# A change to a kernel

A Trainium2 kernel in raw Bass. Each change is traced through the code before it is run; then its result is given, and at the end why.

## The inputs

From the reference program:

~~~python
kernel_name = 'mk_adaln_ffn_d4_seqx_r8_2e5187'
~~~

The reference program's inputs, by name, type and shape:

~~~text
x: float32 [64, 32, 512]
cond_128: float32 [64, 128]
fside_S_0: float32 [32]
L0_cond_weight: float32 [32, 8, 9]
L0_cond_c_weight: float32 [32, 128]
L0_ffn_base_W: float32 [512, 512]
L0_ffn_gate_W: float32 [28, 512]
L0_ffn_lora_A: float32 [28, 8, 512]
L0_ffn_lora_B: float32 [28, 512, 8]
L1_cond_W0: float32 [128, 128]
L1_cond_b0: float32 [128]
L1_cond_W1: float32 [128, 128]
L1_cond_b1: float32 [128]
L1_cond_W2: float32 [128, 8]
L1_cond_b2: float32 [8]
L1_cond_weight: float32 [8, 32, 32, 1]
L1_cond_bias_k: float32 [8, 32]
L1_ffn_w: float32 [512, 512]
L1_ffn_b: float32 [512]
L2_cond_W0: float32 [128, 128]
L2_cond_b0: float32 [128]
L2_cond_W1: float32 [128, 128]
L2_cond_b1: float32 [128]
L2_cond_W2: float32 [128, 8]
L2_cond_b2: float32 [8]
L2_cond_weight: float32 [8, 32, 32, 1]
L2_cond_bias_k: float32 [8, 32]
L2_ffn_W_gate: float16 [1792, 512]
L2_ffn_W_up: float16 [1792, 512]
L2_ffn_W_down: float16 [512, 1792]
L3_cond_W0: float32 [128, 128]
L3_cond_b0: float32 [128]
L3_cond_W1: float32 [128, 128]
L3_cond_b1: float32 [128]
L3_cond_W2: float32 [128, 8]
L3_cond_b2: float32 [8]
L3_cond_weight: float32 [8, 32, 32, 1]
L3_cond_bias_k: float32 [8, 32]
L3_ffn_gate_w: float32 [513, 3]
L3_ffn_gate_b: float32 [3]
L3_ffn_w1: float32 [3, 512, 512]
L3_ffn_b1: float32 [3, 512]
L3_ffn_w2: float32 [3, 512, 512]
L3_ffn_b2: float32 [3, 512]
~~~

## The kernel

This version passes the check below. Parts that the changes do not touch are left out, as marked.

~~~python
from contextlib import ExitStack
import concourse.bass as bass
from concourse import mybir
F32 = mybir.dt.float32
F32R = mybir.dt.float32r
I32 = mybir.dt.int32
BF16 = mybir.dt.bfloat16
U32 = mybir.dt.uint32
ALU = mybir.AluOpType
ACT = mybir.ActivationFunctionType
AX = mybir.AxisListType
P = 128
BATCH, CH, D = 64, 32, 512
BPT = P // CH
TILES = BATCH // BPT
# ... lines 16 to 18 left out
KT = D // P
TAPS, CONV_GROUPS = 9, 4
PH = 4
# ... lines 22 to 24 left out
ER = E0 * RANK
HB = ER // 2
LORA_SCALE = 2.0
MIX = 8
MIXC = 132
HID = 128
COND_LAYERS = 3
AGW = CH * CH
AGB = AGW + CH
# ... lines 34 to 39 left out
FT = D // P
VIS = int(CH * 0.3)
LAG2, HSLOTS = 2, 3
SLOTS, SINGLE, EARLY = BATCH // BPT, 14, 10
# ... lines 44 to 50 left out
class Chain:
    def __init__(self, eng, sem):
        self.eng, self.sem, self.base, self.k = eng, sem, 0, 0
    def begin(self, base):
        self.base, self.k = base, 0
    def link(self, ins):
        self.k += 1
        ins.then_inc(self.sem, 1)
        self.eng.wait_ge(self.sem, self.base + self.k)
# ... lines 60 to 64 left out
def build(nc, x_rows, x_taps, cond_t, fside, cw_t, conv_w, l0_w, l0_ga, l0_lb,
          mlp_w01, mlp_w2, mlp_b01, mlp_b2, mix_w, l1_w, l1_b,
          wg, wu, wd, gate_w, gate_w_last, gate_b, w1, b1, w2, b2, out):
    with ExitStack() as ctx:
        def sb(name, shape, dt, stack=ctx):
            return stack.enter_context(nc.sbuf_tensor(name, shape, dt))
        def sem(name):
            return ctx.enter_context(nc.semaphore(name))
# ... lines 73 to 76 left out
        aggd = nc.dram_tensor("aggd", [COND_LAYERS * BATCH, AGB], F32, kind="Internal").ap()
# ... lines 78 to 95 left out
        ones = sb("ones", [P, P], F32)
# ... lines 97 to 101 left out
        with ExitStack() as st:
            conv_raw = sb("conv_raw", [P, SHIFTS, P], F32, st)
            ga_raw = sb("ga_raw", [P, KT, ER + E0], F32, st)
            w0_raw = sb("w0_raw", [P, KT, D], F32, st)
            lb_raw = sb("lb_raw", [HB, 2, D], F32, st)
            w1_raw = sb("w1_raw", [P, KT, D], F32, st)
            wq_rows = sb("wq_rows", [P, KT, D], BF16, st)
            condt = sb("condt", [P, BATCH], F32, st)
            cw4 = sb("cw4", [P, P], F32, st)
            fs4 = sb("fs4", [P, 1], F32, st)
            mw01 = sb("mw01", [P, COND_LAYERS, 2, HID], F32, st)
# ... lines 113 to 129 stand in the diff
        wur = sb("wur", [P, MT * D], F32R)
        with ExitStack() as st:
            wda = sb("wda", [P, W1_AT + 8 * D * 2], F32R, st)
        with ExitStack() as st:
# ... lines 134 to 137 left out
        with ExitStack() as st:
# ... lines 139 to 163 left out
            gah = sb("gah", [P, KT, ER + E0], F32R, st)
            gal = sb("gal", [P, KT, ER + E0], F32R, st)
            w0h = sb("w0h", [P, KT, D], F32R, st)
            w0l = sb("w0l", [P, KT, D], F32R, st)
            lbh = sb("lbh", [HB, 2, D], F32R, st)
# ... lines 169 to 211 left out
        rt = sb("rt", [P, 200], F32)
# ... lines 213 to 221 left out
        bank = [ctx.enter_context(nc.psum_tensor(f"bank{i}", [P, 512], F32)) for i in range(8)]
        p_cv, p_tt, p_gh, p_c1, p_qt, p_y1 = bank[0], bank[1], bank[2], bank[4], bank[5], bank[6]
        p_ga, p_ht = p_gh[:, 0:ER + E0], p_gh[0:HB, 256:512]
        p_y0 = (bank[3], bank[7])
# ... lines 226 to 232 stand in the diff
        s_m1, s_g1, s_at, s_att, s_atc, s_agc = (
            sem(f"s_{n}") for n in "m1 g1 at att atc agc".split())
        s_sw, s_wqf, s_wqr, s_wqt, s_wqc = (sem(f"s_{n}") for n in "sw wqf wqr wqt wqc".split())
        ch_set = sem("ch_set")
        d_tap, d_xin, d_st1 = ([sem(f"d_{n}{i}") for i in range(2)] for n in "tap xin st1_".split())
        (s_taph, s_tapl, s_cv, s_cvs, s_tt, s_t0h, s_t0l, s_ga, s_gd, s_ge, s_hm, s_ht, s_hth, s_htl, s_base, s_y0,
         s_x1, s_x1h, s_x1l, s_x1b, s_bdf, s_bdh, s_bdl, s_cd1, s_c1, s_qb, s_qt, s_qtc, s_y1, s_yt, s_x2) = (
            sem(f"s1_{n}") for n in ("taph tapl cv cvs tt t0h t0l ga gd ge hm ht hth htl base y0 "
                                     "x1 x1h x1l x1b bdf bdh bdl cd1 c1 qb qt qtc y1 yt x2").split())
        ch_gate, ch_q = sem("ch_gate"), sem("ch_q")
        d_xc = [sem(f"d_xc{i}") for i in range(2)]
        d_bias, d_xres, d_st = sem("d_bias"), sem("d_xres"), sem("d_st")
        s_xch, s_xclp, s_xcld, s_gf, s_gh, s_gl, s_cond, s_tf, s_th, s_tld, s_tlp, s_res, s_tr2, s_te2 = (
            sem(f"s2_{n}") for n in "xch xclp xcld gf gh gl cond tf th tld tlp res tr2 te2".split())
        d_w2, d_raw = sem("d_w2"), sem("d_raw")
        d_late = [sem(f"d_late{i}") for i in range(2)]
        s_w3, s_w4 = sem("s_w3"), sem("s_w4")
        s_gate, s_up, s_sil, s_hf, s_hh, s_hl, s_down = (sem(f"s2_{n}") for n in "gate up sil hf hh hl down".split())
        d_b1, d_b2, d_tsd, d_gsd = (sem(f"d3_{n}") for n in "b1 b2 tsd gsd".split())
        d_gb, d_out = ([sem(f"d3_{n}{i}") for i in range(2)] for n in "gb out".split())
        d_gt, d_gg = [sem(f"d3_gt{i}") for i in range(3)], [sem(f"d3_gg{i}") for i in range(4)]
        (s_k, s_x3h, s_x3l, s_c3, s_te, s_lg, s_rsum, s_dd, s_ee, s_miss, s_gates, s_cls, s_clsd, s_ranks,
         s_hot, s_perm, s_idx) = (sem(f"r_{n}") for n in ("k x3h x3l c3 te lg rsum dd ee miss gates cls clsd ranks "
                                                         "hot perm idx").split())
        (s_xt, s_xth, s_xtl, s_pre, s_s1, s_f1, s_f2, s_hw, s_tr, s_hth3, s_htl3, s_dn, s_out) = (
            sem(f"s3_{n}") for n in "xt xth xtl pre s1 f1 f2 hw tr hth htl dn out".split())
        d_end, s_prod = sem("d3_end"), sem("s3_prod")
        ch_rt, ch_b, ch_xb = sem("ch_rt"), sem("ch_b"), sem("ch_xb")
        block = ctx.enter_context(nc.Block())
        @block.sync
        def _(sp):
# ... lines 264 to 273 left out
                sp.dma_start(xd[t], xo[:, t % 2]).then_inc(d_st1[t % 2], 16)
            load_tap(0)
            sp.dma_start(condt[:], cond_t).then_inc(d_cond, 16)
# ... lines 277 to 283 stand in the diff
            load_xin(0)
            sp.dma_start(w1_raw[:], l1_w).then_inc(d_w1, 16)
# ... lines 286 to 291 stand in the diff
                sp.wait_ge(s_agc, 3 * (l + 1))
                sp.dma_start(aggd[l * BATCH:(l + 1) * BATCH, :], aggs[:, l]).then_inc(d_agg, 16)
            def tables(l):
                sp.wait_ge(d_agg, 16 * (l + 1))
                mixed = aggd[l * BATCH:(l + 1) * BATCH, :].rearrange("(t b) n -> b t n", b=BPT)
                for b in range(BPT):
                    rows = slice(CH * b, CH * (b + 1))
                    dst = ag1[rows] if l == 0 else ag23[rows, (l - 1) * TILES:l * TILES]
                    sp.dma_start(dst, mixed[b, :, 0:AGW].rearrange("t (i o) -> i t o", i=CH)).then_inc(d_tab, 16)
                for b in range(BPT):
                    rows = slice(CH * b, CH * (b + 1))
                    sp.dma_start(bcol23[rows, (l - 1) * TILES:l * TILES] if l else bcol1[rows],
                                 mixed[b, :, AGW:AGB].rearrange("t o -> o t"),
# ... lines 305 to 316 left out
            def load_bias():
                sp.dma_start(bias23[:].rearrange("p (b o) -> p b o", o=CH),
                             aggd[BATCH:GT * BPT + BATCH, AGW:AGB].partition_broadcast(P)).then_inc(d_bias, 16)
# ... lines 320 to 389 left out
            rows = [sp.value_load(idx[CH * q:CH * q + 1, SLOTS - 1:SLOTS], min_val=0, max_val=(BATCH - 1) * CH) for q in (0, 1)]
# ... lines 391 to 393 left out
            for q, at in zip((0, 1), rows):
                sp.dma_start(out.rearrange("t p d -> (t p) d")[bass.ds(at, CH), :],
                             ob[CH * q:CH * (q + 1), (SLOTS - 1) % 2]).then_inc(d_end, 16)
            sp.wait_ge(d_end, 16 * BPT)
        @block.gpsimd
        def _(pool):
            nc.gpsimd.memset(ident[:], 0.0).then_inc(s_const, 1)
            nc.gpsimd.memset(mask4[:], 1.0).then_inc(s_const, 1)
            nc.gpsimd.memset(first[:], 0.0).then_inc(s_const, 1)
            nc.gpsimd.memset(ones[:], 1.0).then_inc(s_const, 1)
            nc.gpsimd.iota(iota[:], [[1, E0]], base=0, channel_multiplier=0,
                           allow_small_or_imprecise_dtypes=True).then_inc(s_const, 1)
            pool.wait_ge(s_const, 5)
            nc.gpsimd.affine_select(out=ident[:], in_=ident[:], compare_op=ALU.not_equal, fill=1.0, base=0,
                                    pattern=[[-1, P]], channel_multiplier=1).then_inc(s_const, 1)
            nc.gpsimd.affine_select(out=mask4[:], in_=mask4[:], compare_op=ALU.is_ge, fill=0.0, base=0,
                                    pattern=[[-CH, BPT]], channel_multiplier=1).then_inc(s_const, 1)
            nc.gpsimd.affine_select(out=first[:].rearrange("p (b c) -> p b c", c=CH),
                                    in_=first[:].rearrange("p (b c) -> p b c", c=CH), compare_op=ALU.not_equal,
                                    fill=1.0, base=0, pattern=[[-CH, BPT], [0, CH]], channel_multiplier=1).then_inc(s_const, 1)
# ... lines 414 to 420 stand in the diff
                        dst[:, n].rearrange("p (b o) -> p b o", b=BPT),
                        table[:, n:n + 1, :].to_broadcast([P, BPT, CH]),
                        mask4[:].unsqueeze(2).to_broadcast([P, BPT, CH]), ALU.mult)
                return ins
            def tap_lo(t):
                pool.wait_ge(s_taph, t + 1)
                nc.gpsimd.tensor_tensor(tapl[:], tap[:, t % 2], taph[:].bitcast(F32), ALU.subtract).then_inc(s_tapl, 1)
            def x1_lo(t):
                pool.wait_ge(s_x1h, t + 1)
                nc.gpsimd.tensor_tensor(x1l[:], x1[:], x1h[:].bitcast(F32), ALU.subtract).then_inc(s_x1l, 1)
            def diag_lo(t):
                pool.wait_ge(s_bdh, t + 1)
                nc.gpsimd.tensor_tensor(bd1l[:, t % 2], bd1f[:, t % 2], bd1h[:, t % 2].bitcast(F32),
                                        ALU.subtract).then_inc(s_bdl, 1)
# ... lines 435 to 456 left out
            def diag_rest(n):
                pool.wait_ge(s_gh, n + 1)
                nc.gpsimd.tensor_tensor(bdl[:], bdf[:], bdh[:].bitcast(F32), ALU.subtract).then_inc(s_gl, 1)
            def x_lo(c, j):
                pool.wait_ge(s_xch, c * GT + j + 1)
                nc.gpsimd.tensor_tensor(xcl[:, j % 2], xc[:, j % 2], xch[:, j % 2].bitcast(F32), ALU.subtract).then_inc(s_xclp, 1)
            def t_lo():
                for kt in (0, 2):
                    pool.wait_ge(s_th, kt + 1)
                    nc.gpsimd.tensor_tensor(tl[:, kt], tf[:, kt], th[:, kt].bitcast(F32), ALU.subtract).then_inc(s_tlp, 1)
            W2_COLS = KT * M2 // W2_CHUNKS
            def load_w2(q, matrices):
                cols = slice(q * W2_COLS, (q + 1) * W2_COLS)
                for dst, src in matrices:
                    pool.dma_start(dst[:, cols], src[:, cols]).then_inc(d_w2, 16)
            def step(t):
                x1_lo(t - 1)
                diag_lo(t - 1)
                if t + 2 < TILES:
                    tap_lo(t + 2)
# ... lines 477 to 486 left out
                if t == 2:
                    pool.wait_ge(d_agg, 16 * COND_LAYERS)
                    pool.wait_ge(s_wqt, 4)
                    pool.wait_ge(s_w0l, KT)
                    pool.wait_ge(s_gas, 2)
                    pool.wait_ge(s_lbs, 2)
                    pool.wait_ge(s_atc, 1)
# ... lines 494 to 511 stand in the diff
                nc.gpsimd.tensor_scalar(w1_raw[:, k], w1_raw[:, k], wsc[:, 2, k:k + 1], MAGIC, ALU.mult, ALU.add).then_inc(s_wqf, 1)
            x1_lo(0)
            diag_tile(0)
            diag_lo(0)
            tap_lo(3)
# ... lines 517 to 526 left out
            def split3(e):
                at = W1_AT + e * 8 * D
                for half in range(2):
                    done = 8 * e + 4 * half
                    if done:
                        pool.wait_ge(s_w3, done)
# ... lines 533 to 537 left out
                    for k in range(2):
                        hi = slice(at + (2 * half + k) * D, at + (2 * half + k + 1) * D)
                        lo = slice(hi.start + KT * D, hi.stop + KT * D)
                        pool.wait_ge(s_w3, done + k + 1)
                        nc.gpsimd.tensor_tensor(wda[:, lo], raw3[:, k], wda[:, hi].bitcast(F32), ALU.subtract).then_inc(s_w3, 1)
            LATE_W = ([("w2", n) for n in range(6)] + [x for k in range(KT) for x in (("w2", 6 + k), ("w1", k))]
                      + [("w2", 10), ("w2", 11)])
            def late_load(n):
                kind, k = LATE_W[n]
                src = w2[:, k // FT, k % FT] if kind == "w2" else w1[:, 2, k]
                pool.dma_start(raw3[:, n % 2], src).then_inc(d_late[n % 2], 16)
            def late_split(n):
# ... lines 550 to 559 left out
                nc.gpsimd.tensor_tensor(lo, raw3[:, n % 2], hi.bitcast(F32), ALU.subtract).then_inc(s_w4, 1)
# ... lines 561 to 563 left out
            def constants():
# ... lines 565 to 578 left out
                def blocks(m, op, base, step, channel):
                    view = m[:].rearrange("p (b c) -> p b c", c=CH)
                    return nc.gpsimd.affine_select(out=view, in_=view, compare_op=op, fill=0.0, base=base,
                                                   pattern=[[step, BPT], [0, CH]], channel_multiplier=channel).then_inc(s_k, 1)
                blocks(mvis, ALU.is_ge, 0, -CH, 1)
                blocks(mtxt, ALU.is_ge, -VIS, -CH, 1)
                nc.gpsimd.affine_select(out=selw[:, 60:64], in_=selw[:, 60:64], compare_op=ALU.not_equal, fill=1.0, base=0,
                                        pattern=[[-CH, BPT]], channel_multiplier=1).then_inc(s_k, 1)
                nc.gpsimd.affine_select(out=low[:], in_=low[:], compare_op=ALU.is_ge, fill=0.0, base=-1,
                                        pattern=[[1, BATCH]], channel_multiplier=-1).then_inc(s_k, 1)
# ... lines 589 to 591 left out
            def x3_lo(c, j):
                pool.wait_ge(s_x3h, c * GT + j + 1)
                nc.gpsimd.tensor_tensor(xcl[:, j % 2], xres[:, j], xch[:, j % 2].bitcast(F32), ALU.subtract).then_inc(s_x3l, 1)
# ... lines 595 to 688 left out
        def _(act):
# ... lines 690 to 694 left out
            def tap_hi(t):
                act.wait_ge(d_tap[t % 2], 16 * (t // 2 + 1))
                if t >= 1:
                    act.wait_ge(s_cv, t)
                nc.scalar.activation(taph[:], tap[:, t % 2], ACT.Copy).then_inc(s_taph, 1)
            def conv_out(t):
                act.wait_ge(s_cv, t + 1)
                if t >= 1:
                    act.wait_ge(s_tt, t)
                for b in range(BPT):
                    ins = nc.scalar.activation(cvf[:, b], p_cv[:, b * P:(b + 1) * P], ACT.Identity,
                                               bias=biasb[:, t * BPT + b:t * BPT + b + 1])
                ins.then_inc(s_cvs, 1)
            def t0_hi(t):
                act.wait_ge(s_tt, t + 1)
                if t >= 1:
                    act.wait_ge(s_base, t)
                nc.scalar.activation(t0h[:].rearrange("p a n -> p (a n)"), p_tt[:], ACT.Copy).then_inc(s_t0h, 1)
# ... lines 713 to 735 stand in the diff
            def mixed(l):
                act.wait_ge(s_att, l + 2)
                for src, c0, c1_ in ((bank[5], 0, 3), (bank[6], 3, 6), (bank[4], 6, 8)):
                    nc.scalar.activation(aggs[:, l, c0 * MIXC:c1_ * MIXC], src[0:BATCH, 0:(c1_ - c0) * MIXC], ACT.Copy).then_inc(s_agc, 1)
            def x1_hi(t):
# ... lines 741 to 743 left out
                nc.scalar.activation(x1h[:], x1[:], ACT.Copy).then_inc(s_x1h, 1)
            def diag_hi1(t):
# ... lines 746 to 748 left out
                nc.scalar.activation(bd1h[:, t % 2], bd1f[:, t % 2], ACT.Copy).then_inc(s_bdh, 1)
            def gate_exp(t):
                act.wait_ge(s_gd, t + 1)
                nc.scalar.activation(gs[:, 4:5], gs[:, 3:4], ACT.Exp).then_inc(s_ge, 1)
            def integers_t(t):
# ... lines 754 to 756 left out
                nc.scalar.activation(qt[:].rearrange("p a n -> p (a n)"), p_qt[:].bitcast(BF16)[:, 0:D],
                                     ACT.Copy).then_inc(s_qtc, 1)
            def hidden_hi(t):
# ... lines 760 to 762 left out
                nc.scalar.activation(hts[:, 0].rearrange("p b n -> p (b n)"), p_ht, ACT.Copy).then_inc(s_hth, 1)
# ... lines 764 to 770 left out
            def x_hi(c, j, k, wait_cond=True):
# ... lines 772 to 774 left out
                nc.scalar.activation(xch[:, j % 2], xc[:, j % 2], ACT.Copy).then_inc(s_xch, 1)
            def diag_hi(n):
                act.wait_ge(s_gf, n + 1)
                nc.scalar.activation(bdh[:], bdf[:], ACT.Copy).then_inc(s_gh, 1)
            def t_hi():
                for kt in range(KT):
                    act.wait_ge(s_tf, kt + 1)
                    nc.scalar.activation(th[:, kt], tf[:, kt], ACT.Copy).then_inc(s_th, 1)
            def t_hi_p(c):
                for kt in range(KT):
                    act.wait_ge(s_tr2, (c - 1) * KT + kt + 1)
                    nc.scalar.activation(th[:, kt], p_pre[kt][:], ACT.Copy).then_inc(s_th, 1)
# ... lines 787 to 797 left out
            def step(t):
                x1_hi(t - 1)
                diag_hi1(t - 1)
                gate_exp(t)
                if t + 1 < TILES:
                    conv_out(t + 1)
                if t + 2 < TILES:
                    tap_hi(t + 2)
# ... lines 806 to 812 left out
                if t + 1 < TILES:
                    t0_hi(t + 1)
                if t < TILES - 1:
# ... lines 816 to 841 stand in the diff
            conv_out(2)
            mixed(2)
            tap_hi(3)
            t0_hi(2)
# ... lines 846 to 857 left out
            def x3_hi(c, j):
# ... lines 859 to 863 left out
                nc.scalar.activation(xch[:, j % 2], xres[:, j], ACT.Copy).then_inc(s_x3h, 1)
            def x3_last_hi(k):
# ... lines 866 to 868 left out
                nc.scalar.activation(xlh[:], xres[:, GT - 1 - k], ACT.Copy).then_inc(s_x3h, 1)
# ... lines 870 to 880 left out
            def route_exp(c):
                act.wait_ge(s_dd, c + 1)
                nc.scalar.activation(rt[:, EE:EE + 8], rt[:, DD:DD + 8], ACT.Exp).then_inc(s_ee, 1)
# ... lines 884 to 889 left out
            for s in range(GROUPS):
                c = s - 1
                for m in range(MT):
# ... lines 893 to 903 left out
                    nc.scalar.activation(hh[:, m % HSLOTS], hf[:, m % 2], ACT.Copy).then_inc(s_hh, 1)
# ... lines 905 to 925 left out
            def tokens_hi(t):
# ... lines 927 to 929 left out
                nc.scalar.activation(xch[:, t % 2], bank[3][:], ACT.Copy).then_inc(s_xth, 1)
            def hidden3_hi(p):
# ... lines 932 to 934 left out
                nc.scalar.activation(hth[:, p % 2], bank[7 - p % 2][:], ACT.Copy).then_inc(s_hth3, 1)
            def functions(p):
# ... lines 937 to 942 left out
                if kind in "AB1":
                    nc.scalar.activation(f2[:, p % 2], s1[:, p % 2], ACT.Gelu).then_inc(s_f2, 1)
            def bias_products(t):
# ... lines 946 to 950 left out
                if t < SINGLE:
                    act.wait_ge(s_idx, 1 if t < EARLY else 2)
                    lacks = flags(act.value_load(meta[0:1, t:t + 1], min_val=0, max_val=2))
                    rows_ = [b2c[:, bass.ds(lacks[0] * D, D)], b2c[:, bass.ds(2 * D - lacks[1] * D, D)]]
                    gates = (GF, GS)
                else:
                    rows_, gates = [b2c[:, e * D:(e + 1) * D] for e in range(E3)], (A0, G1, G2)
                if t:
                    act.wait_ge(ch_xb, BIAS_SUMS[t])
                for dst, src, g in zip(prods, rows_, gates):
                    nc.scalar.activation(dst, src, ACT.Copy, scale=xgg[:, t % 4, g:g + 1]).then_inc(s_prod, 1)
# ... lines 962 to 985 left out
            rows = [act.value_load(idx[CH * q:CH * q + 1, SLOTS - 1:SLOTS], min_val=0, max_val=(BATCH - 1) * CH) for q in (2, 3)]
# ... lines 987 to 989 left out
            for q, at in zip((2, 3), rows):
                act.dma_start(out.rearrange("t p d -> (t p) d")[bass.ds(at, CH), :],
                              ob[CH * q:CH * (q + 1), (SLOTS - 1) % 2]).then_inc(d_end, 16)
            act.wait_ge(d_end, 16 * BPT)
        @block.vector
        def _(dve):
# ... lines 996 to 1001 stand in the diff
            v.tensor_tensor(gal[:], ga_raw[:], gah[:].bitcast(F32), ALU.subtract).then_inc(s_gas, 1)
            def t0_lo(t):
# ... lines 1004 to 1011 stand in the diff
            def softmax_one():
                dve.wait_ge(s_m1, 2 * COND_LAYERS + 2)
                dve.wait_ge(d_mlp, 64)
                logits = bank[4][0:BATCH, 0:COND_LAYERS * MIX].rearrange("p (l k) -> p l k", k=MIX)
                chain.link(v.tensor_tensor(att[:], logits, mb2[:], ALU.add))
                chain.link(v.tensor_reduce(attm[:, 0, :], att[:], AX.X, ALU.max))
                v.tensor_tensor(att[:], att[:], rows(0), ALU.subtract).then_inc(s_at, 1)
            def softmax_two():
                dve.wait_ge(s_g1, 2 * COND_LAYERS + 2)
# ... lines 1021 to 1031 stand in the diff
                dve.wait_ge(ch_gate, t * GATE_LINKS + k)
            def quant_done(t, k):
                dve.wait_ge(ch_q, t * QUANT_LINKS + k)
            def row_sum_0(t):
# ... lines 1036 to 1042 left out
            def absmax(t):
                dve.wait_ge(s_c1, t + 1)
                v.tensor_reduce(sx[:, 0:1], c1[:], AX.X, ALU.max, apply_absolute_value=True).then_inc(ch_q, 1)
# ... lines 1046 to 1051 left out
            def rounded(t):
                quant_done(t, 3)
                v.tensor_scalar(c1[:], c1[:], sx[:, 2:3], MAGIC, ALU.mult, ALU.add).then_inc(ch_q, 1)
            def integers(t):
# ... lines 1056 to 1058 left out
                v.tensor_scalar(qb[:], c1[:], MAGIC, QMAX, ALU.subtract, ALU.min).then_inc(s_qb, 1)
# ... lines 1060 to 1065 left out
            def hidden_lo(t):
                dve.wait_ge(s_hth, t + 1)
                v.tensor_tensor(hts[:, 1].rearrange("p b n -> p (b n)"), p_ht,
                                hts[:, 0].rearrange("p b n -> p (b n)").bitcast(F32), ALU.subtract).then_inc(s_htl, 1)
            def gating(t, q):
# ... lines 1071 to 1079 left out
                v.tensor_tensor(gs[:, 3:4], mx8[:, 1:2], mx8[:, 0:1], ALU.subtract).then_inc(s_gd, 1)
# ... lines 1081 to 1087 left out
            def gated(t):
# ... lines 1089 to 1102 left out
                v.tensor_tensor(hm[:].rearrange("p (e r) -> p e r", r=RANK),
                                p_ga[:, 0:ER].rearrange("p (e r) -> p e r", r=RANK),
                                g0[:, 2].unsqueeze(2).to_broadcast([P, E0, RANK]), ALU.mult).then_inc(s_hm, 1)
            def weight_scales():
                dve.wait_ge(d_w1, 16)
                chain.link(v.tensor_reduce(wsc[:, 0, :], w1_raw[:], AX.X, ALU.max, apply_absolute_value=True))
                chain.link(v.tensor_scalar(wsc[:, 1, :], wsc[:, 0, :], 1.0 / QMAX, QEPS, ALU.mult, ALU.max))
# ... lines 1110 to 1124 left out
                        v.tensor_copy(wq[:, k], bank[6 - k // 2][:].bitcast(BF16)[:, (k % 2) * D:(k % 2 + 1) * D]).then_inc(s_wqc, 1)
                if t >= 2:
                    scaled_back(t - 2)
            def weight_integers():
# ... lines 1129 to 1146 stand in the diff
            def quantised(t):
                absmax(t)
                scale(t)
                inverse(t)
                rounded(t)
                integers(t)
            def x_lo(c, tiles=(2, 3)):
                for j in tiles:
                    dve.wait_ge(s_xch, c * GT + j + 1)
                    v.tensor_tensor(xcl[:, j % 2], xc[:, j % 2], xch[:, j % 2].bitcast(F32), ALU.subtract).then_inc(s_xcld, 1)
            def t_rows():
                dve.wait_ge(s_cond, GT)
                dve.wait_ge(d_bias, 16)
                def lo(kt):
                    dve.wait_ge(s_th, kt + 1)
                    v.tensor_tensor(tl[:, kt], tf[:, kt], th[:, kt].bitcast(F32), ALU.subtract).then_inc(s_tld, 1)
# ... lines 1163 to 1167 left out
            def t_lo_p(c):
                for kt in range(KT):
                    dve.wait_ge(s_th, c * KT + kt + 1)
                    v.tensor_tensor(tl[:, kt], p_pre[kt][:], th[:, kt].bitcast(F32), ALU.subtract).then_inc(s_tld, 1)
            def residual(c, done, value):
                dve.wait_ge(done, value)
# ... lines 1174 to 1191 left out
            def logits(c, k, experts=range(E3)):
# ... lines 1193 to 1200 left out
                if E3 - 1 in experts:
                    v.tensor_reduce(rt[:, ABS + j:ABS + j + 1], tf[:, j], AX.X, ALU.add, apply_absolute_value=True).then_inc(s_lg, 1)
# ... lines 1203 to 1214 left out
            def others(c):
# ... lines 1216 to 1222 left out
                v.tensor_tensor(rt[:, DD:DD + 8].rearrange("p (q j) -> p q j", q=2),
                                rt[:, TMP + 36:TMP + 44].rearrange("p (q j) -> p q j", q=2),
                                col(TMP + 28).unsqueeze(1).to_broadcast([P, 2, GT]), ALU.subtract).then_inc(s_dd, 1)
                a0, b0, c0 = (col(LL + 12 + GT * e) for e in range(E3))
# ... lines 1227 to 1309 left out
            def indices(ph):
# ... lines 1311 to 1313 left out
                part = idf[:, 0, 0:n * BPT].rearrange("p (t q) -> p t q", q=BPT)
# ... lines 1315 to 1365 left out
            def hidden3_lo(p):
                dve.wait_ge(s_hth3, p + 1)
                v.tensor_tensor(htl[:, p % 2], bank[7 - p % 2][:], hth[:, p % 2].bitcast(F32), ALU.subtract).then_inc(s_htl3, 1)
# ... lines 1369 to 1444 left out
        def _(pe):
            mm = nc.tensor.matmul
            def conv(t):
                pe.wait_ge(s_tapl, t + 1)
                if t >= 1:
                    pe.wait_ge(s_cvs, t)
                n = 0
                for s in range(SHIFTS):
                    for w, x in parts((cvh[:, s], cvl[:, s]), (taph[:, :, s:s + P], tapl[:, :, s:s + P])):
                        last = mm(p_cv[:].rearrange("p (b n) -> p b n", b=BPT), w, x, start=(n == 0), stop=(n == 3 * SHIFTS - 1))
                        n += 1
                last.then_inc(s_cv, 1)
            def positions(t):
                pe.wait_ge(s_cvs, t + 1)
                if t >= 1:
                    pe.wait_ge(s_t0l, t)
                both = p_tt[:].rearrange("p (a b c) -> p a b c", a=PH, b=BPT)
                for b in range(BPT):
                    last = nc.tensor.transpose(both[:, :, b], cvf[:, b], ident[:])
                last.then_inc(s_tt, 1)
            def keep_busy(n):
# ... lines 1466 to 1486 stand in the diff
                    last = mm(bank[4][0:BATCH, l * MIX:(l + 1) * MIX], hid2[:, l], mw2[:, l], start=True, stop=True)
                last.then_inc(s_m1, 1)
# ... lines 1489 to 1505 stand in the diff
                for k in range(PH):
                    if ready:
                        pe.wait_ge(ready, k + 1)
                    for x, w in ((t0h, weights[0]), (t0h, weights[1]), (t0l, weights[0])):
                        last = mm(dst, x[:, k], w[:, k, :], start=(n == 0), stop=(stop and n == 3 * PH - 1),
# ... lines 1511 to 1513 left out
            def router(t):
                pe.wait_ge(s_t0l, t + 1)
                if t == 0:
                    pe.wait_ge(s_gas, 2)
                else:
                    pe.wait_ge(s_htl, t)
                features(p_ga, (gah, gal), True).then_inc(s_ga, 1)
            def base(t):
                if t >= 2:
                    pe.wait_ge(s_x1, t - 1)
                features(p_y0[t % 2][:], (w0h, w0l), False, None if t else s_w0l).then_inc(s_base, 1)
            def hidden(t):
                pe.wait_ge(s_hm, t + 1)
                if t >= 1:
                    pe.wait_ge(s_htl, t)
                for b in range(2):
                    last = nc.tensor.transpose(p_ht[:, b * P:(b + 1) * P], hm[:, b * HB:(b + 1) * HB], ident[:])
                last.then_inc(s_ht, 1)
            def lora(t):
                pe.wait_ge(s_htl, t + 1)
                if t == 0:
                    pe.wait_ge(s_lbs, 2)
                for b in range(2):
                    for n, (x, w) in enumerate(parts((hts[:, 0, b], hts[:, 1, b]), (lbh[:, b], lbl[:, b]))):
                        last = mm(p_y0[t % 2][:], x, w, start=False, stop=(b == 1 and n == 2), skip_group_check=True)
                last.then_inc(s_y0, 1)
# ... lines 1540 to 1558 left out
            def linear1(t):
# ... lines 1560 to 1562 left out
                for k in range(KT):
                    last = mm(p_y1[:], qt[:, k], wq[:, k], start=(k == 0), stop=(k == KT - 1))
                last.then_inc(s_y1, 1)
            def weights_t():
                pe.wait_ge(s_wqr, KT)
                pe.wait_ge(s_agc, 9)
                for k in range(KT):
                    for o in range(KT):
                        last = nc.tensor.transpose(bank[6 - k // 2][:].bitcast(BF16)[:, (k % 2) * D + o * P:(k % 2) * D + (o + 1) * P],
                                                   wq_rows[:, o, k * P:(k + 1) * P], identb[:])
# ... lines 1573 to 1580 stand in the diff
                    conv(t + 1)
                if t == 1:
                    mixed(2)
# ... lines 1584 to 1595 stand in the diff
                if t == 1:
                    weights_t()
# ... lines 1598 to 1604 stand in the diff
                for j in tiles:
                    if j < 2:
                        pe.wait_ge(s_xclp, j + 1)
                    else:
                        pe.wait_ge(s_xcld, j - 1)
                    for kt in (0, 1, 3, 2):
                        if j == 0 and kt == 2 and last_tile:
                            pe.wait_ge(s_htl, TILES)
                        cols = slice(kt * P, (kt + 1) * P)
                        xp = (xch[:, j % 2, cols], xcl[:, j % 2, cols])
                        for n, (x, w) in enumerate(parts(xp, (bdh[:, j], bdl[:, j]))):
                            last = mm(p_pre[kt][:, j * P:(j + 1) * P], x, w, start=(n == 0), stop=(n == 2))
# ... lines 1617 to 1683 left out
            def router_sums(c):
# ... lines 1685 to 1688 left out
                mm(ps[:, 32:44], first[:], rt[:, LL:LL + 12], start=True, stop=True).then_inc(s_rsum, 1)
# ... lines 1690 to 1850 left out
def kernel(**inputs):
# ... lines 1852 to 1866 left out
    for s in range(PH):
        for j in range(SHIFTS):
            for p in range(PH):
                if 0 <= PH * j + s - p < TAPS:
                    for g in range(CONV_GROUPS):
                        o = slice(g * gc, (g + 1) * gc)
                        conv_w[s, o, j, p, o] = w[o, :, PH * j + s - p].T
    lora_a = v["L0_ffn_lora_A"].reshape(ER, D)
    names = [f"L{l}_cond_" for l in (1, 2, 3)]
    host = {
        "x_rows": v["x"].reshape(TILES, P, D),
        "x_taps": x_taps,
        "cond_t": v["cond_128"].T,
        "fside": _np.tile(v["fside_S_0"], PH).reshape(P, 1),
        "cw_t": _np.tile(v["L0_cond_c_weight"].T, (1, PH)),
        "conv_w": conv_w.reshape(P, SHIFTS, P),
        "l0_w": v["L0_ffn_base_W"].reshape(D, P, PH).transpose(1, 2, 0),
        "l0_ga": _np.concatenate([lora_a, v["L0_ffn_gate_W"]]).reshape(ER + E0, P, PH).transpose(1, 2, 0),
        "l0_lb": v["L0_ffn_lora_B"].transpose(0, 2, 1).reshape(2, HB, D).transpose(1, 0, 2),
        "mlp_w01": _np.stack([_np.stack([v[n + "W0"], v[n + "W1"]], 1) for n in names], 1),
        "mlp_w2": _np.stack([v[n + "W2"] for n in names], 1),
        "mlp_b01": _np.stack([_np.stack([v[n + "b0"], v[n + "b1"]], 1) for n in names], 1),
        "mlp_b2": _np.stack([v[n + "b2"] for n in names]),
# ... lines 1890 to 1896 stand in the diff
        "wu": by_unit(v["L2_ffn_W_up"]),
        "wd": tiled(v["L2_ffn_W_down"].T).reshape(P, MT * D),
        "gate_w": v["L3_ffn_gate_w"][:D].T,
        "gate_w_last": v["L3_ffn_gate_w"][D],
        "gate_b": v["L3_ffn_gate_b"],
        "w1": v["L3_ffn_w1"].reshape(E3, KT, P, D).transpose(2, 0, 1, 3),
        "b1": v["L3_ffn_b1"],
# ... lines 1904 to 1909 stand in the diff
        a = _np.ascontiguousarray(host[name])
        arrays[f"in_{name}_dram"] = a
        args.append(nc.dram_tensor(f"in_{name}_dram", a.shape, _mybir.dt.from_np(a.dtype), kind="ExternalInput").ap())
# ... lines 1913 to 1915 left out
    return r.results[0]["out_0_dram"].reshape(BATCH, CH, D)
~~~

## The check

Each version is built for the chip and then run in the instruction-level simulator with its race detector on. The run must end, and the outputs must be finite and agree with the reference within bounds. A version can fail by a data race, a semaphore race, a deadlock, NaN or inf, wrong values, a read of memory that it has not written, or a refusal by the build. The simulator fills memory that was never written with NaN and refuses most reads of bytes that still belong to an earlier tile. The race detector takes semaphore waits and drains, with what follows from them, as order. Queue order serves between TensorE's matmuls and transposes, except in the row-tile case below; on another engine it does not order a compute instruction's write after an earlier compute instruction's read, whatever the distance. It also counts as data races, when nothing orders them, two engines on one PSUM bank and 32-partition quadrant, reads included; two matmuls from different row tiles of one tiling mode into one bank and quadrant; and two Pool instructions in which different Q7 cores both read or both write the same 16 partitions, the cores being counted from each operand's start partition. A wait on an engine's compute instruction covers its earlier compute instructions. Most reads of SBUF or PSUM bytes last written under another tensor's name are refused, padding included.

## Change 1, to the kernel above

~~~diff
--- before.py
+++ after.py
@@ -113,17 +113,18 @@
             mw2 = sb("mw2", [P, COND_LAYERS, MIX], F32, st)
             mb01 = sb("mb01", [P, COND_LAYERS, 2], F32, st)
             mb2 = sb("mb2", [BATCH, COND_LAYERS, MIX], F32, st)
-            mixr = sb("mixr", [BATCH, COND_LAYERS, MIXC], F32, st)
-            mixh = sb("mixh", [BATCH, COND_LAYERS, MIXC], F32R, st)
-            mixl = sb("mixl", [BATCH, COND_LAYERS, MIXC], F32R, st)
-            mix3 = sb("mix3", [3 * MIX, AGB // MIXC, COND_LAYERS, MIXC], F32R, st)
+            mixr = sb("mixr", [3 * CH, COND_LAYERS, 3 * MIXC], F32, st)
+            mixh = sb("mixh", [3 * CH, COND_LAYERS, 3 * MIXC], F32R, st)
+            mix3 = sb("mix3", [3 * CH, COND_LAYERS, 3 * MIXC], F32R, st)
+            minus = sb("minus", [3 * CH, 3 * MIX], F32, st)
+            minus1 = sb("minus1", [3 * CH, 1], F32, st)
             hid1 = sb("hid1", [P, COND_LAYERS, BATCH], F32, st)
             hid2 = sb("hid2", [P, COND_LAYERS, BATCH], F32, st)
             att = sb("att", [BATCH, COND_LAYERS, MIX], F32, st)
             atte = sb("atte", [BATCH, COND_LAYERS, MIX], F32, st)
             attm = sb("attm", [BATCH, 3, COND_LAYERS], F32, st)
-            att3 = sb("att3", [BATCH, COND_LAYERS, 3, MIX], F32R, st)
-            attt = sb("attt", [3 * MIX, COND_LAYERS, BATCH], F32R, st)
+            att3 = sb("att3", [BATCH, COND_LAYERS, 3, CH], F32R, st)
+            attt = sb("attt", [3 * CH, COND_LAYERS, BATCH], F32R, st)
             aggs = sb("aggs", [BATCH, COND_LAYERS, AGB], F32, st)
             wsc = sb("wsc", [P, 3, KT], F32, st)
         wgr = sb("wgr", [P, MT * D], F32R)
@@ -226,7 +227,7 @@
         p_acc, p_pre = bank[4:8], bank[0:4]
         d_cond, d_mlp, d_mix, d_conv, d_ga, d_w0, d_lb, d_w1, d_l3 = (
             sem(f"d_{n}") for n in "cond mlp mix conv ga w0 lb w1 l3".split())
-        s_mix, d_mst = sem("s_mix"), sem("d_mst")
+        s_mix, s_w0p = sem("s_mix"), sem("s_w0p")
         d_sw, d_swb, d_agg, d_tab, d_b1b = (sem(f"d_{n}") for n in "sw swb agg tab b1b".split())
         s_const, s_junk = sem("s_const"), sem("s_junk")
         s_cvw, s_gas, s_w0s, s_w0l, s_lbs = (sem(f"s_{n}") for n in "cvw gas w0s w0l lbs".split())
@@ -277,7 +278,7 @@
             sp.dma_start(cw4[:], cw_t).then_inc(d_cond, 16)
             sp.dma_start(fs4[:], fside).then_inc(d_cond, 16)
             sp.dma_start(ga_raw[:], l0_ga).then_inc(d_ga, 16)
-            sp.dma_start(mixr[:], mix_w).then_inc(d_mix, 16)
+            sp.dma_start(mixr[:, 0], mix_w[:, 0]).then_inc(d_mix, 16)
             sp.dma_start(w0_raw[:], l0_w).then_inc(d_w0, 16)
             load_tap(1)
             sp.dma_start(lb_raw[:], l0_lb).then_inc(d_lb, 16)
@@ -286,6 +287,8 @@
             load_xin(1)
             sp.dma_start(b1b[:], l1_b.partition_broadcast(P)).then_inc(d_b1b, 16)
             load_tap(2)
+            sp.wait_ge(d_mix, 16)
+            sp.dma_start(mixr[:, 1:], mix_w[:, 1:]).then_inc(d_mix, 16)
             sp.dma_start(gwb[:], gate_w_last.partition_broadcast(P)).then_inc(d_l3, 16)
             sp.dma_start(gbb[:], gate_b.partition_broadcast(P)).then_inc(d_l3, 16)
             def store_agg(l):
@@ -414,7 +417,11 @@
             pool.wait_ge(s_const, 8)
             nc.gpsimd.affine_select(out=mask4[:], in_=mask4[:], compare_op=ALU.is_ge, fill=0.0, base=CH - 1,
                                     pattern=[[CH, BPT]], channel_multiplier=-1).then_inc(s_const, 1)
-            pool.wait_ge(s_const, 9)
+            nc.gpsimd.memset(minus[:], 0.0).then_inc(s_const, 1)
+            pool.wait_ge(s_const, 10)
+            nc.gpsimd.affine_select(out=minus[:].rearrange("p (g k) -> p g k", k=MIX),
+                                    in_=minus[:].rearrange("p (g k) -> p g k", k=MIX), compare_op=ALU.not_equal,
+                                    fill=-1.0, base=-MIX, pattern=[[-CH, 3], [-1, MIX]], channel_multiplier=1).then_inc(s_const, 1)
             def block_diag(dst, table):
                 for n in range(dst.shape[1]):
                     ins = nc.gpsimd.tensor_tensor(
@@ -494,18 +501,20 @@
                 load_w2((t - 2) // 2, ((wgr, wg), (wur, wu)) if t % 2 else ((wda, wd),))
                 x_after_1(t - 2)
             tap_lo(0)
-            def stack_rows(r, part):
-                pool.dma_start(mix3[r * MIX:(r + 1) * MIX].rearrange("k c l n -> k c (l n)"),
-                               part.rearrange("q l n -> q (l n)")).then_inc(d_mst, 16)
+            def rounded(dst, src, done):
+                nc.gpsimd.tensor_scalar(dst, src, 1.0, 1.0, ALU.mult, ALU.mult).then_inc(done, 1)
+            pool.wait_ge(d_ga, 16)
+            rounded(gah[:], ga_raw[:], s_gas)
             pool.wait_ge(d_mix, 16)
-            nc.gpsimd.tensor_scalar(mixh[:], mixr[:], 1.0, 1.0, ALU.mult, ALU.mult).then_inc(s_mix, 1)
-            pool.wait_ge(s_mix, 1)
-            stack_rows(0, mixh[:])
-            stack_rows(2, mixh[:])
+            rounded(mixh[:, 0], mixr[:, 0], s_mix)
+            tap_lo(1)
+            pool.wait_ge(d_w0, 16)
+            rounded(w0h[:, 2], w0_raw[:, 2], s_w0p)
+            rounded(w0h[:, 3], w0_raw[:, 3], s_w0p)
             pool.wait_ge(s_mix, 2)
-            stack_rows(1, mixl[:])
-            tap_lo(1)
-            pool.wait_ge(s_lbs, 2)
+            pool.wait_ge(s_hm, 1)
+            pool.wait_ge(d_mix, 32)
+            rounded(mixh[:, 1:], mixr[:, 1:], s_mix)
             tap_lo(2)
             pool.wait_ge(s_sw, 1)
             for k in range(KT):
@@ -713,23 +722,23 @@
             tap_hi(0)
             act.wait_ge(d_conv, 16)
             nc.scalar.activation(cvh[:], conv_raw[:], ACT.Copy).then_inc(s_cvw, 1)
+            act.wait_ge(s_const, 4)
+            nc.scalar.activation(rt[:, 192:193], ones[:, 0:1], ACT.Gelu)
             act.wait_ge(s_m1, 1)
             act.wait_ge(d_cond, 48)
             nc.scalar.activation(biasb[:], bank[7][:, 0:BATCH], ACT.Identity, bias=fs4[:]).then_inc(s_g1, 1)
+            act.wait_ge(s_g1, 1)
+            conv_out(0)
             act.wait_ge(d_mlp, 64)
             act.wait_ge(s_m1, COND_LAYERS + 1)
             for l in range(COND_LAYERS):
                 nc.scalar.activation(hid1[:, l], bank[5][:, l * BATCH:(l + 1) * BATCH], ACT.Gelu,
                                      bias=mb01[:, l, 0:1]).then_inc(s_g1, 1)
-            act.wait_ge(d_ga, 16)
-            nc.scalar.activation(gah[:], ga_raw[:], ACT.Copy).then_inc(s_gas, 1)
-            act.wait_ge(s_g1, 1)
-            conv_out(0)
+            t0_hi(0)
             act.wait_ge(s_m1, 2 * COND_LAYERS + 1)
             for l in range(COND_LAYERS):
                 nc.scalar.activation(hid2[:, l], bank[6][:, l * BATCH:(l + 1) * BATCH], ACT.Gelu,
                                      bias=mb01[:, l, 1:2]).then_inc(s_g1, 1)
-            t0_hi(0)
             tap_hi(1)
             def w0_hi(k):
                 nc.scalar.activation(w0h[:, k], w0_raw[:, k], ACT.Copy).then_inc(s_w0s, 1)
@@ -816,26 +825,24 @@
                     mixed1(t - 1)
                 if t == 9:
                     diag_hi(0)
+            act.wait_ge(s_at, 1)
+            nc.scalar.activation(atte[:], att[:], ACT.Exp).then_inc(s_g1, 1)
             act.wait_ge(d_w0, 16)
             w0_hi(0)
+            gate_exp(0)
             w0_hi(1)
-            act.wait_ge(s_at, 1)
-            nc.scalar.activation(atte[:], att[:], ACT.Exp).then_inc(s_g1, 1)
-            gate_exp(0)
-            w0_hi(2)
-            w0_hi(3)
-            act.wait_ge(d_lb, 16)
-            nc.scalar.activation(lbh[:], lb_raw[:], ACT.Copy).then_inc(s_lbs, 1)
             conv_out(1)
             act.wait_ge(s_const, 9)
             nc.scalar.activation(identb[:], ident[:], ACT.Copy).then_inc(s_atc, 1)
             act.wait_ge(s_att, 1)
-            nc.scalar.activation(attt[:].rearrange("k l b -> k (l b)"), bank[5][0:3 * MIX, 0:COND_LAYERS * BATCH],
+            nc.scalar.activation(attt[:].rearrange("k l b -> k (l b)"), bank[5][0:3 * CH, 0:COND_LAYERS * BATCH],
                                  ACT.Copy).then_inc(s_atc, 1)
+            act.wait_ge(d_lb, 16)
+            nc.scalar.activation(lbh[:], lb_raw[:], ACT.Copy).then_inc(s_lbs, 1)
             t0_hi(1)
-            tap_hi(2)
             hidden_hi(0)
             mixed(0)
+            tap_hi(2)
             mixed(1)
             gate_exp(1)
             x1_hi(0)
@@ -996,6 +1003,9 @@
             v = nc.vector
             chain = Chain(dve, ch_set)
             v.memset(junk[:], 1.0).then_inc(s_junk, 1)
+            v.memset(att3[:].bitcast(F32), 0.0)
+            dve.wait_ge(s_const, 11)
+            chain.link(v.tensor_reduce(minus1[:], minus[:], AX.X, ALU.add))
             dve.wait_ge(s_cvw, 1)
             v.tensor_tensor(cvl[:], conv_raw[:], cvh[:].bitcast(F32), ALU.subtract).then_inc(s_cvw, 1)
             dve.wait_ge(s_gas, 1)
@@ -1004,8 +1014,11 @@
                 dve.wait_ge(s_t0h, t + 1)
                 v.tensor_tensor(t0l[:].rearrange("p a n -> p (a n)"), p_tt[:], t0h[:].rearrange("p a n -> p (a n)").bitcast(F32),
                                 ALU.subtract).then_inc(s_t0l, 1)
-            dve.wait_ge(s_mix, 1)
-            v.tensor_tensor(mixl[:], mixr[:], mixh[:].bitcast(F32), ALU.subtract).then_inc(s_mix, 1)
+            def mix_rows(part, done):
+                dve.wait_ge(s_mix, done)
+                v.scalar_tensor_tensor(mix3[:, part], mixh[:, part].bitcast(F32), minus1[:], mixr[:, part], ALU.mult,
+                                       ALU.add).then_inc(s_mix, 1)
+            mix_rows(slice(0, 1), 1)
             t0_lo(0)
             def rows(n):
                 return attm[:, n, :].unsqueeze(2).to_broadcast([BATCH, COND_LAYERS, MIX])
@@ -1021,11 +1034,16 @@
                 chain.link(v.tensor_reduce(attm[:, 1, :], atte[:], AX.X, ALU.add))
                 chain.link(v.reciprocal(attm[:, 2, :], attm[:, 1, :]))
                 chain.link(v.tensor_tensor(att[:], atte[:], rows(2), ALU.mult))
-                chain.link(v.tensor_copy(att3[:, :, 0], att[:]))
-                v.tensor_copy(att3[:, :, 1], att3[:, :, 0].bitcast(F32))
-                v.tensor_tensor(att3[:, :, 2], att[:], att3[:, :, 0].bitcast(F32), ALU.subtract).then_inc(s_at, 1)
+                every = att[:].unsqueeze(2).to_broadcast([BATCH, COND_LAYERS, 3, MIX])
+                chain.link(v.tensor_copy(att3[:, :, :, 0:MIX], every))
+                v.tensor_copy(att3[:, :, :, MIX:2 * MIX], every)
+                v.tensor_tensor(att3[:, :, :, 2 * MIX:3 * MIX], every, att3[:, :, :, 0:MIX].bitcast(F32),
+                                ALU.subtract).then_inc(s_at, 1)
             def w0_lo(k):
-                dve.wait_ge(s_w0s, k + 1)
+                if k < 2:
+                    dve.wait_ge(s_w0s, k + 1)
+                else:
+                    dve.wait_ge(s_w0p, k - 1)
                 v.tensor_tensor(w0l[:, k], w0_raw[:, k], w0h[:, k].bitcast(F32), ALU.subtract).then_inc(s_w0l, 1)
             GATE_LINKS, QUANT_LINKS = 9, 4
             def gate_done(t, k):
@@ -1129,18 +1147,17 @@
                 for k in range(KT):
                     dve.wait_ge(s_wqf, k + 1)
                     v.tensor_scalar(wq_rows[:, k], w1_raw[:, k], MAGIC, QMAX, ALU.subtract, ALU.min).then_inc(s_wqr, 1)
-            w0_lo(0)
-            w0_lo(1)
             softmax_one()
+            softmax_two()
             gating(0, None)
-            softmax_two()
-            w0_lo(2)
-            w0_lo(3)
+            for k in range(KT):
+                w0_lo(k)
             gated(0)
             dve.wait_ge(s_lbs, 1)
             v.tensor_tensor(lbl[:], lb_raw[:], lbh[:].bitcast(F32), ALU.subtract).then_inc(s_lbs, 1)
             hidden_lo(0)
             t0_lo(1)
+            mix_rows(slice(1, COND_LAYERS), 3)
             weight_scales()
             for t in range(1, TILES):
                 step(t)
@@ -1466,21 +1483,21 @@
                 for _ in range(n):
                     mm(bank[3][:], junk[:].bitcast(BF16)[:, 0:P], junk[:].bitcast(BF16)[:, 0:512], start=True, stop=True)
             pe.wait_ge(s_junk, 1)
-            keep_busy(15)
+            keep_busy(14)
+            pe.wait_ge(s_cvw, 2)
+            conv(0)
             pe.wait_ge(d_cond, 48)
             mm(bank[7][:, 0:BATCH], cw4[:], condt[:], start=True, stop=True).then_inc(s_m1, 1)
             pe.wait_ge(d_mlp, 64)
             for l in range(COND_LAYERS):
                 mm(bank[5][:, l * BATCH:(l + 1) * BATCH], mw01[:, l, 0], condt[:], start=True, stop=True).then_inc(s_m1, 1)
-            pe.wait_ge(s_cvw, 2)
-            conv(0)
+            keep_busy(4)
+            pe.wait_ge(s_const, 9)
+            positions(0)
             pe.wait_ge(s_g1, COND_LAYERS + 1)
             for l in range(COND_LAYERS):
                 mm(bank[6][:, l * BATCH:(l + 1) * BATCH], mw01[:, l, 1], hid1[:, l], start=True, stop=True).then_inc(s_m1, 1)
             keep_busy(4)
-            pe.wait_ge(s_const, 9)
-            positions(0)
-            keep_busy(5)
             def scores():
                 pe.wait_ge(s_g1, 2 * COND_LAYERS + 1)
                 for l in range(COND_LAYERS):
@@ -1489,17 +1506,17 @@
             def mixing_weights():
                 pe.wait_ge(s_at, 2)
                 for l in range(COND_LAYERS):
-                    last = nc.tensor.transpose(bank[5][0:3 * MIX, l * BATCH:(l + 1) * BATCH],
+                    last = nc.tensor.transpose(bank[5][0:3 * CH, l * BATCH:(l + 1) * BATCH],
                                                att3[:, l].rearrange("b r k -> b (r k)").bitcast(F32), ident[0:BATCH, 0:BATCH])
                 last.then_inc(s_att, 1)
             def mixed(l):
-                pe.wait_ge(d_mst, 48)
+                pe.wait_ge(s_mix, 2 if l == 0 else 4)
                 pe.wait_ge(s_atc, 2)
                 if l > 0:
                     pe.wait_ge(s_agc, 3 * l)
-                for dst, c0, c1_ in ((bank[5], 0, 3), (bank[6], 3, 6), (bank[4], 6, 8)):
-                    last = mm(dst[0:BATCH, 0:(c1_ - c0) * MIXC].rearrange("b (c n) -> b c n", n=MIXC), attt[:, l],
-                              mix3[:, c0:c1_, l], start=True, stop=True)
+                for g, (dst, n) in enumerate(((bank[5], 3), (bank[6], 3), (bank[4], 2))):
+                    rows_ = slice(g * CH, g * CH + 3 * MIX)
+                    last = mm(dst[0:BATCH, 0:n * MIXC], attt[rows_, l], mix3[rows_, l, 0:n * MIXC], start=True, stop=True)
                 last.then_inc(s_att, 1)
             def features(dst, weights, stop, ready=None):
                 n = 0
@@ -1573,8 +1590,6 @@
                     last.then_inc(s_wqt, 1)
             def step(t):
                 router(t)
-                if t == 0:
-                    scores()
                 if t == 1:
                     mixed(1)
                 if t + 1 < TILES:
@@ -1584,12 +1599,8 @@
                 base(t)
                 if t >= 2:
                     integers_t(t - 2)
-                if t == 0:
-                    mixing_weights()
                 if t + 1 < TILES:
                     positions(t + 1)
-                if t == 0:
-                    mixed(0)
                 hidden(t)
                 if t >= 1:
                     mix1(t - 1)
@@ -1598,7 +1609,17 @@
                 if t >= 2:
                     linear1(t - 2)
                 lora(t)
-            for t in range(TILES - 1):
+            scores()
+            keep_busy(3)
+            router(0)
+            conv(1)
+            mixing_weights()
+            base(0)
+            positions(1)
+            mixed(0)
+            hidden(0)
+            lora(0)
+            for t in range(1, TILES - 1):
                 step(t)
             def cond(tiles, last_tile=False):
                 pe.wait_ge(s_gl, 1)
@@ -1890,7 +1911,7 @@
         "mix_w": _np.concatenate([
             _np.stack([v[n + "weight"][..., 0].transpose(0, 2, 1).reshape(MIX, AGW) for n in names], 1),
             _np.stack([v[n + "bias_k"] for n in names], 1)], 2).reshape(
-                MIX, COND_LAYERS, AGB // MIXC, MIXC).swapaxes(1, 2).reshape(BATCH, COND_LAYERS, MIXC),
+                MIX, COND_LAYERS, AGB),
         "l1_w": tiled(v["L1_ffn_w"]),
         "l1_b": v["L1_ffn_b"],
         "wg": by_unit(v["L2_ffn_W_gate"]),
@@ -1904,6 +1925,13 @@
         "w2": v["L3_ffn_w2"].reshape(E3, FT, P, D).transpose(2, 0, 1, 3),
         "b2": v["L3_ffn_b2"],
     }
+    rows = host["mix_w"]
+    host["mix_w"] = _np.zeros((3, CH, COND_LAYERS, 3 * MIXC), rows.dtype)
+    for g in range(3):
+        part = rows[:, :, 3 * g * MIXC:3 * (g + 1) * MIXC]
+        for r in range(3):
+            host["mix_w"][g, r * MIX:(r + 1) * MIX, :, :part.shape[2]] = part
+    host["mix_w"] = host["mix_w"].reshape(3 * CH, COND_LAYERS, 3 * MIXC)
     nc = _bacc.Bacc("TRN2", target_bir_lowering=False, num_devices=1)
     arrays, args = {}, []
     for name in _ORDER:
~~~

### Trace

1. Hunks in order.
- Tiles: mixr/mixh/mix3 become [96, 3, 396]; mixl goes; minus [96,24] and minus1 [96,1] arrive; att3 is [64,3,3,32], attt [96,3,64].
- Semaphores: d_mst becomes s_w0p.
- sync: mixr loads as layer 0, then layers 1 and 2 after `wait_ge(d_mix, 16)`.
- Pool: minus built, s_const reaches 11; Pool rounds gah, mixh, w0h[2:4]; stack_rows and `wait_ge(s_lbs, 2)` go.
- ACT: Gelu warm-up into rt[:,192:193]; conv_out(0), t0_hi(0), Exp, lbh, tap_hi(2) move.
- DVE: att3 memset, minus1, mix_rows, w0_lo waits, new order.
- PE: conv(0) and positions(0) move, mixed uses row groups 0/32/64, step(0) is unrolled.
- Host: mix_w is replicated.

2. Host layout. AGB = 1056 and 3*MIXC = 396. Parts are 396, 396 and 264 columns, with zeros behind the third. Rows g*32 + r*8 + k for r<3 hold part g; rows 24..31 stay zero, so mixr is fully written by DMA. Shape (3,32,3,396) reshapes to [96,3,396], matching the tile.

3. minus. The affine value is p - 8 - 32g - k, fill -1 where it is zero, over [96,3,8]. Thus rows 32g+8..32g+15 each have one -1; the row sum minus1 is -1 for r=1 and 0 otherwise. mix3 = mixh*minus1 + mixr gives mixr for r=0 and r=2 (rounded on the F32R write) and mixr - mixh for r=1. att3 has hi, hi, lo at r=0,1,2. The sum is hi*hi + hi*lo + lo*hi, as before. Every row group carries the same three blocks, since `every` broadcasts over three groups.

4. s_const counts. Five first, three selects to 8, mask4 makes 9, minus memset 10, select 11. Does memset before the mask4 select is done make 10 ambiguous? Pool waits at 10, needing both. Pool completes its increments in queue order in the checker's sense (a wait covers earlier instructions of the engine). The first block already issues several increments with waits such as `act.wait_ge(s_const, 4)` possible inside a run of five, and ACT only reads ones, instruction 4. Values 9 read ident, final at 6. Closed. block_diag's mask4 read follows Pool's wait at 10, which covers 9.

5. DVE start. `v.memset(att3[:].bitcast(F32), 0.0)` has no increment; the first Chain link waits on the later tensor_reduce, which covers it. The chain base begins at 0 and k counts: the added link gives 1, later ones follow k. Do later hard-coded ch_set values exist elsewhere? Only chain uses ch_set in the printed lines. No printed line calls `chain.begin`. Closed.

6. s_mix. Pool rounding layer 0: 1. DVE mix_rows(0:1, 1) waits 1, makes 2. Pool waits 2, then rounds layers 1 and 2: 3. DVE waits 3, makes 4. PE waits 2 for mixed(0), 4 for the rest. Strictly alternating, so no ambiguity. d_mix: 16 then 32, second DMA issued after the wait at 16, ordered. minus1 read by DVE as pointer scalar follows its chain wait. All SBUF inputs start at partition 0, the same quadrant.

7. gah. Pool writes it with s_gas 1; DVE waits 1 and makes 2. PE router(0) waits 2. No ACT writer remains. w0h[2:4] by Pool with s_w0p 1 and 2; DVE w0_lo(2) waits 1, w0_lo(3) waits 2. base(0) waits s_w0l k+1 per k; that covers DVE's w0_lo(k), which waited for w0h[k]. Are Pool's other waits on s_w0s present? `pool.wait_ge(s_w0l, KT)` only is shown.

8. Pool deadlock test. Pool waits s_hm 1 before rounding layers 1 and 2; s_hm comes from DVE gated(0). DVE before that: mix_rows(0:1), t0_lo(0), softmax_one, softmax_two, gating(0), w0_lo x4, gated. These need s_mix 1, s_w0p 2 and s_w0s 2, all before Pool's wait in program order. tap_lo(1) needs s_taph 2, ACT tap_hi(1), which waits s_cv 1. Then conv(1) waits s_tapl 2, given. tap_lo(2) needs tap_hi(2), now after mixed(0), and must overwrite tapl only after conv(1): s_taph 3 follows ACT's s_cv 2. Fine.

9. ACT order. Gelu; biasb needs s_m1 1; conv_out(0) needs s_cv 1; PE now has conv(0) before the s_m1 matmul, and conv(0) needs s_cvw 2 and s_tapl 1. s_cvw 2 from DVE waits s_const 11 and s_cvw 1; Pool gives 11 early. t0_hi(0) needs s_tt 1 after positions(0), which waits s_cvs 1: given. But t0_hi(0) comes after three hid1 Gelus, which PE issues before positions(0); no cycle. hid2 needs s_m1 7, after PE's s_g1 4. Exp waits s_at 1: DVE softmax_one waits s_m1 8 from scores. PE scores waits s_g1 7. DVE reaches softmax after t0_lo(0), needing t0_hi(0): earlier. Good.

10. softmax_two waits s_g1 8, Exp first on ACT. gate_exp(0) waits s_gd from gating(0), which needs router(0). Router waits s_gas 2 and s_t0l 1, before conv(1). w0_hi(1) after gate_exp(0); DVE w0_lo(1) follows gating(0), whose own exp wait is met. conv_out(1) needs conv(1), preceding mixing_weights on PE. attt waits s_att 1 from mixing_weights, which waits s_at 2. lbh then; lbl needs s_lbs 1, after gated; hidden(0) on PE after mixed(0), which needs s_atc 2; hidden needs s_hm. base(0) precedes positions(1), needing s_cvs 2: given. t0_hi(1) needs s_tt 2 and s_base 1. hidden_hi(0) follows. DVE lbl waits ACT lbh, which waits att only. No cycle.

11. PSUM. bank 5: hid1 products read by ACT before transposes (s_g1). Scores in bank 4 read by DVE before s_at 1; mixed(0) writes bank 4 after s_at 2. base(0) writes p_y0[0] = bank[3], shared with keep_busy on the same engine: queue order, full row tile. mixed(0)'s three matmuls sit at start partitions 0, 32 and 64 with K=24, three row tiles, into banks 5, 6 and 4 separately. Row tiles against other matmuls: mixed(0) g=1 writes bank 6 after hid2's products there, full-array, read by ACT. mixed(1) writes g per bank identically. The detector names different row tiles of one tiling mode. Later bank 4 users (linear c1, transposes) go through s_agc. Closed.

12. Does bank 7 collide? biasb reads bank 7 by ACT, base(1) writes it much later, after positions(1) and s_cvs 2 from ACT. p_cv is bank 0, p_tt bank 1. conv(1) waits s_cvs 1. Closed.

13. rt[:,192:193] written by ACT, and rt is declared outside the setup stack; its address may overlay setup tiles. Is rt within fresh space? The stacks at lines 101 to 169 are exited before rt is allocated, so rt sits after whatever persistent tiles stand. The setup tiles (conv_raw 2 KiB scale up to aggs 12.4 KiB) end at some offset; wgr, wur follow over that space. Several later stacks overlay each other. rt's column 192 was within [P,200], so bounds hold. Whether rt overlaps a setup tile rests on left-out lines; rt comes late, after the large wgr/wur (each MT*D words) and the phase-1 stack, likely past the setup area. If within the phase-1 stack's exit point, it would lie just after persistent tiles, possibly under setup or phase-1 tiles.

14. Sizes: setup growth. mixr, mixh, mix3 are 4752 B each, 14256 against 3*1584 + 12672 = 17424; att3 +864 (288 to 1152); minus 100. Setup shrinks, so the layout over wgr/wur is no worse. wgr is unlikely to precede release of setup data: load_w2 starts at t≥2 in step with waits on d_agg 48, s_wqt, s_w0l, s_gas, s_lbs 2, s_atc 1. Removed d_mst has no missing reader: mix3's last reader is mixed(2), ahead of d_agg 48. mixh, minus likewise. Pool's removed s_lbs wait recurs there.

15. Operand legality: tensor_scalar on Pool with F32R output is the form mixh already used. The scalar_tensor_tensor mix_rows has F32 inputs and F32R output. PE row slices start 0, 32, 64, legal quadrant starts; output starts 0. attt comes from bank[5][0:96], transposes of [64,96] giving 96 partitions by 64. `every` is a 4-D broadcast [64,3,3,8]; att3[:,:,:,0:8] is strided 4-D, within the access pattern's four dims. att3 zero padding 24..31 written under its own name.

16. Forecast: the riskiest access is mixed's three row tiles and the early write of rt[:,192:193]; the former has separate banks and the s_mix waits 2 and 4, the latter is in bounds. No cycle or unordered access showed in the printed lines, so a pass is expected, with the rt overlay the residue.

Verdict before the run: it passes the check (chance of passing: 66 in 100).

### Result

The version passed the check. It also gave the right result on a Trainium2 chip.

## Why change 1 passed

A near version failed with a semaphore race:

~~~text
SemaphoreRace: Pool (I-322) waits for semaphore $102 d_mix >= 16, which can be met by SP (I-57) (incremented it to 16) and also by SP (I-61) (incremented it to 32): on hardware the wait may pass after either.
~~~

From that version to this one:

~~~diff
--- before.py
+++ after.py
@@ -283,5 +283,4 @@
             load_tap(1)
             sp.dma_start(lb_raw[:], l0_lb).then_inc(d_lb, 16)
-            sp.dma_start(mixr[:, 1:], mix_w[:, 1:]).then_inc(d_mix, 16)
             load_xin(0)
             sp.dma_start(w1_raw[:], l1_w).then_inc(d_w1, 16)
@@ -289,4 +288,6 @@
             sp.dma_start(b1b[:], l1_b.partition_broadcast(P)).then_inc(d_b1b, 16)
             load_tap(2)
+            sp.wait_ge(d_mix, 16)
+            sp.dma_start(mixr[:, 1:], mix_w[:, 1:]).then_inc(d_mix, 16)
             sp.dma_start(gwb[:], gate_w_last.partition_broadcast(P)).then_inc(d_l3, 16)
             sp.dma_start(gbb[:], gate_b.partition_broadcast(P)).then_inc(d_l3, 16)
~~~

The easiest place to break was `d_mix`, which two loads of `mixr` now increment: layer 0 takes it to 16, layers 1 and 2 to 32. Pool reads layer 0 after `pool.wait_ge(d_mix, 16)` in front of `rounded(mixh[:, 0], mixr[:, 0], s_mix)`. That wait means "layer 0 has landed" only if the second load cannot add to the count first.

The line that secures this is `sp.wait_ge(d_mix, 16)` directly before `sp.dma_start(mixr[:, 1:], mix_w[:, 1:])`. SP issues the second load only once the first is complete, so 16 has one source, and `pool.wait_ge(d_mix, 32)` covers both.

The near version issued the second load after the `lb_raw` load with no wait. Its message names the result: Pool's wait for `d_mix >= 16` could be met by SP (I-57) or SP (I-61). I-57 is likely the layer 0 load and I-61 the load of layers 1 and 2.

The deciding rule is in the message; the Trainium skill's DMA page agrees. Two DMAs in flight on one semaphore can fill the count together, because their engines finish independently, so a wait can pass before the first has fully landed. The near version on a chip: not run.

The trace in hindsight. Step 6 decided it: "second DMA issued after the wait at 16, ordered", with `s_mix` alternating 1, 2, 3, 4.

False or unsupported words:
- Step 8: "all before Pool's wait in program order". `s_w0s` 2 comes from `w0_hi(0)` and `w0_hi(1)` on ACT, not Pool.
- Step 9: "three hid1 Gelus, which PE issues". ACT issues them; PE issues the matmuls that feed them.
- Step 10: "gating(0), whose own exp wait is met". The one printed line of `gating` raises `s_gd`, on which `gate_exp(0)` waits. No printed line of it waits for that exp, and lines around it are left out, so the words are unsupported.
- Step 10: "which waits att only". `lbh` also has a wait of its own, `act.wait_ge(d_lb, 16)`.
- Step 11: "Later bank 4 users (linear c1, transposes) go through s_agc". The printed transposes behind an `s_agc` wait, those of `weights_t`, write banks 6 and 5, and `linear1` writes bank 6. The matmuls into `p_c1`, which is bank 4, are not printed.

Steps 13 and 14 rested partly on left-out allocation lines and a guess at where `rt` lies. The pass shows that the simulator refused no access there; the chip result shows only a right output.

To carry over. When one DMA load is split into two that increment the same semaphore and a consumer waits on the intermediate value, check that the two cannot both be in flight at that wait, as here, where the second is issued only after a wait for the first one's full count.
